# A change to a kernel

A Trainium2 kernel in raw Bass. Each change is traced through the code before it is run; then its result is given, and at the end why.

## The inputs

The reference program's inputs, by name, type and shape:

~~~text
L0_attn_X: float32 [4, 512, 512]
L0_attn_ln_w: float32 [512]
L0_attn_ln_b: float32 [512]
L0_attn_W_in: float32 [512, 1536]
L0_attn_W_out: float32 [512, 512]
L0_ffn_gate_w: float32 [512, 64]
L0_ffn_bias: float32 [64]
L0_ffn_w_gate: float32 [64, 512, 192]
L0_ffn_w_up: float32 [64, 512, 192]
L0_ffn_w_down: float32 [64, 192, 512]
L0_ffn_ws_gate: float32 [512, 192]
L0_ffn_ws_up: float32 [512, 192]
L0_ffn_ws_down: float32 [192, 512]
~~~

## The kernel

This version passes the check below. Parts that the changes do not touch are left out, as marked.

~~~python
from contextlib import ExitStack
import concourse.bass as bass
import numpy as np
from concourse import mybir
F32 = mybir.dt.float32
F32R = mybir.dt.float32r
U32 = mybir.dt.uint32
ALU = mybir.AluOpType
ACT = mybir.ActivationFunctionType
AX = mybir.AxisListType.X
D = 512
T = 2048
NT = 16
B = 4
S = 512
NH = 16
DH = 32
E = 64
K = 6
F = 192
FH = 96
CAP = 96
NG = 8
KG = 4
ROW = D + E
EPS = 1e-5
BIG = 3.0e38
KB = 1024
NR, NB = 6, 6
NU = 4 * B
R_MASK, R_V8, R_GT, R_EQ, R_KEY = 14, 15, 16, 20, 21
R_GTT, R_REST, R_SEL, R_SELW, R_WTS = 1, 2, 3, 4, 5
NP = 8
C_ID, C_LM, C_IE, C_TK, C_N = 0, 128, 192, 256, 272
def shape_constants():
# ... lines 36 to 49 left out
    return c, (np.tile(r, (4, 1, 1)) * np.sqrt(1.0 / np.sqrt(DH))).astype(np.float32)
def loaded(f, x, n):
    q, r = x // 2, x // 2 % NR
    times = (E // 2 - 1 - r) // NR + 1
    return 16 * n * (times * f.n + q // NR + 1)
def macaron_kernel(nc, X_in, ln_w, ln_b, W_in, W_out, gate_w, bias, w_gate, w_up, w_down,
# ... lines 56 to 58 left out
    with ExitStack() as ctx:
        base = 16 * 1024 + 128
        names = {}
        def at(name, off, shape, dt=F32):
            names[name] = names.get(name, 0) + 1
            return nc.alloc_sbuf_tensor_at(f"{name}_{names[name]}", shape, dt, offset=base + off)
        def sem(name):
            return ctx.enter_context(nc.semaphore(name))
        X = at("X", 0, [128, NT, D])
        cst = at("cst", 32 * KB, [128, C_N])
# ... lines 69 to 71 left out
        ident = cst[:, C_ID:C_ID + 128]
        ps = [ctx.enter_context(nc.psum_tensor(f"ps{i}", [128, 2, 512], F32)) for i in range(4)]
        def bank(i):
            return ps[i // 2][:, i % 2, :]
# ... lines 76 to 79 left out
        s_aw, s_rp, s_wo = sem("s_aw"), sem("s_rp"), sem("s_wo")
        ya_d, yb_d, yc_d = [nc.dram_tensor(n, [T, D], F32, kind="Internal").ap() for n in ("ya_d", "yb_d", "yc_d")]
        wp_d = nc.dram_tensor("wp_d", [128, 2, 4, 3 * D], F32, kind="Internal").ap()
        AW = 156 * KB
        wqk = at("wqk", AW, [128, 2, 4, 2, 128], F32R)
        wv = [at("wv", AW + 16 * KB, [128, 4, D], F32R), at("wv", 131 * KB, [128, 4, D], F32R)]
        wout = at("wout", AW + 24 * KB, [128, 4, D])
        rp = at("rp", AW + 32 * KB, [128, 2, S])
        AT = 35 * KB
        St = [at("St", AT + 16 * KB * j, [98, 2, 4, S], F32R) for j in range(3)]
        xT = [at("xT", AT + 48 * KB + 8 * KB * j, [128, 4, S], F32R) for j in range(2)]
        V = [at("V", AT + 64 * KB + 8 * KB * j, [128, 4, D]) for j in range(2)]
        PT = [at("PT", AT + 80 * KB + 2 * KB * j, [128, S]) for j in range(NP)]
        Y1 = at("Y1", AT + 16 * KB, [128, NT, D])
        HL = at("HL", AT + 104 * KB, [128, 4, S], F32R)
        o = AW + 36 * KB
        cT = [at("cT", AT + 112 * KB + 2 * KB * j, [128, S]) for j in range(4)] + [at("cT", o + 12 * KB, [128, S])]
        mh = at("mh", o, [4, 2, S], F32R)
        t2 = at("t2", o + 4 * KB, [128, 2, S])
        ZH = [at("ZH", o + 8 * KB + 2 * KB * j, [128, D]) for j in range(2)]
# ... lines 100 to 102 left out
        Ln, Ls = [at("Ln", o + 64 * (j + 1), [128, 4, 4]) for j in range(2)]
# ... lines 104 to 107 left out
        OP, NM = [at("sm", o + 608 + 64 * j, [128, NT]) for j in range(2)]
        VEa, SQa, TMa = [at("sm", AW + 48 * KB + 128 * j, [128, 2, NT]) for j in range(3)]
        def hi(k):
            return HL[:, 1 + k, :]
        def lo(k):
            return HL[:, 3 * k, :].bitcast(F32)
        s_y0 = [sem(f"s_y0{i}") for i in range(4)]
        s_yx = [sem(f"s_yx{g}") for g in range(4)]
        s_st = [[sem(f"s_st{j}_{h}") for h in range(4)] for j in range(3)]
        s_m = [sem(f"s_m{j}") for j in range(3)]
        a_ones, a_add = sem("a_ones"), sem("a_add")
        a_bs, a_mv, a_ve, a_sq, a_rs, a_stat = [sem("a_" + x) for x in ("bs", "mv", "ve", "sq", "rs", "stat")]
        a_zh, a_xz, a_tt, a_xF, a_xh, a_xT = [sem("a_" + x) for x in ("zh", "xz", "tt", "xF", "xh", "xT")]
        a_Vmm, a_V, a_P, a_shuf, a_rot, a_cos, a_qk = [sem("a_" + x) for x in ("Vmm", "V", "P", "shuf", "rot", "cos", "qk")]
        a_hi, a_lo, a_sc, a_max, a_den, a_log, a_lse = [sem("a_" + x) for x in ("hi", "lo", "sc", "max", "den", "log", "lse")]
        a_rows, a_mhh, a_mhl = [sem("a_" + x) for x in ("rows", "mhh", "mhl")]
        a_ST, a_exp, a_pv, a_dr, a_O, a_x2 = [sem("a_" + x) for x in ("ST", "exp", "pv", "dr", "O", "x2")]
        wf = [at("wf", (66 + 12 * c) * KB, [128, 3 * D], F32R) for c in range(4)]
# ... lines 126 to 142 left out
        class Ffn:
            def __init__(f, n, y, ring_at, gw_at, ws_at, A1, A2):
# ... lines 145 to 153 left out
                if n == 0:
                    XM = at("XM", A2 + 20 * KB, [128, 4, D])
# ... lines 156 to 187 left out
                f.xn_d = nc.dram_tensor(f"xn_d{n}", [T, ROW], F32, kind="Internal").ap()
                f.roots = [(0, 4), (4, 8), (8, 12), (12, 16)] if n == 0 else [(0, 12), (12, 16)]
            def rooted(f, i):
                return 20 * f.n + 5 * (1 + [lo <= i < hi for lo, hi in f.roots].index(True))
        f1 = Ffn(0, (ya_d, yb_d), [(g, g + 12) for g in (46, 64, 82, 100, 0, 166)], 35, 36, 118, 158)
        f2 = Ffn(1, (o_rows, yc_d), [(36, 48), (107, 119), (125, 137), (143, 18), (0, 12), (165, 177)], 66, 56, 67, 157)
        def stored(e, f, i):
            n = len(f.xn)
            e.wait_ge(s_xn[i % n], 32 * f.n + 16 * (i // n + 1))
        def scattered(e, f, x):
            e.wait_ge(s_out[x % 2], 16 * (E // 2 * f.n + x // 2 + 1))
        has = {}
        turned = []
        def turn(e, who, empty, value):
            has[who] = (len(turned) + 1) % 2
            if len(turned) >= 2:
                e.wait_ge(*turned[-2])
            turned.append((empty, value))
            return bank(has[who])
        def pe_tile(e, f, i):
            e.wait_ge(f_xn, 16 * f.n + i + 1)
            if f.n == 0 and i == 0:
                e.wait_ge(s_c, 32)
            bk = turn(e, (f.n, "xT", i), f_xT, 16 * f.n + i + 1)
            for c in range(4):
                t = e.transpose(bk[:, 128 * c:128 * c + 128], f.xn[i % len(f.xn)][:, 128 * c:128 * c + 128], ident)
            t.then_inc(f_tr, 1)
        def pe_logits(e, f, i):
            e.wait_ge(f_xT, 16 * f.n + i + 1)
            if i == 0:
                e.wait_ge(s_gw, 16 * (f.n + 1))
            for c in range(4):
                t = e.matmul(bank(4 + i // 8)[:, 64 * (i % 8):64 * (i % 8) + 64],
                             f.xnT[:, c, 128 * i:128 * i + 128], f.gw[:, c, :], start=(c == 0), stop=(c == 3))
            if i == NT - 1:
                t.then_inc(f_lg, 1)
# ... lines 224 to 244 left out
        def pe_shared_down(e, f, gq, js=range(4)):
            for j in js:
                i = 4 * gq + j
                if i >= 2:
                    e.wait_ge(f_shc, 16 * f.n + i - 1)
                else:
                    e.wait_ge(f_xT, 16 * f.n + NT)
                e.wait_ge(f_hs, 4 * f.n + gq + 1)
                h = f.hTs[gq % 2]
                e.matmul(bank(i % 2), h[:, 0, 128 * j:128 * j + 128], f.wsd[:, 0, :], start=True, stop=False)
                e.matmul(bank(i % 2), h[0:64, 1, 128 * j:128 * j + 128], f.wsd[0:64, 1, :], start=False, stop=True).then_inc(f_dn, 1)
        def pe_keys(e, f):
            P1 = f.R[2][:, :, :].rearrange("p i e -> p (i e)")
            e.wait_ge(f_step, 21 * f.n + R_KEY)
            e.wait_ge(f_hs, 4 * f.n + (3 if f.n else 2))
            for i in range(8):
                t = e.transpose(bank(4 + i // 4)[:, 128 * (i % 4):128 * (i % 4) + 128], P1[:, 128 * i:128 * i + 128], ident)
            t.then_inc(f_kT, 1)
        def pe_first(e, f):
            e.wait_ge(f_fst, f.n + 1)
            e.transpose(bank(4)[0:CAP, 0:E], f.first[:, :], cst[0:E, C_ID:C_ID + E]).then_inc(f_fT, 1)
# ... lines 266 to 290 left out
        def pe_turned(e, f, x):
            e.wait_ge(s_buf[f.n][x % NB], 16 * (x // NB + 1))
            if x >= 2:
                e.wait_ge(f_bTs, 64 * f.n + x - 1)
            else:
                e.wait_ge(f_shc, 16 * f.n + NT)
            for c in range(4):
                t = e.transpose(bank(x % 2)[:, CAP * c:CAP * c + CAP], f.buf[x % NB][:, 128 * c:128 * c + 128],
                                cst[0:CAP, C_ID:C_ID + CAP])
            t.then_inc(f_bT, 1)
# ... lines 301 to 332 left out
        def pe_experts(e, f):
            for st in range(E // 2 + 2):
                if st < E // 2:
                    for x in (2 * st, 2 * st + 1):
                        pe_turned(e, f, x)
                if 0 <= st - 1 < E // 2:
                    pe_gate_up(e, f, st - 1)
                if st >= 2:
                    pe_down(e, f, st - 2)
        parts = ((0, 0), (0, 1), (1, 0))
        def pe_atile(e, i):
            e.wait_ge(a_zh, i + 1)
            bk = turn(e, ("xF", i), a_xF, i + 1)
            for c in range(4):
                t = e.transpose(bk[:, 128 * c:128 * c + 128], ZH[i % 2][:, c:D:4], ident)
            t.then_inc(a_tt, 1)
        def pe_value(e, i, third):
            j = i % 4
            if third == 0:
                e.wait_ge(a_xT, i + 1)
                if i == 0:
                    e.wait_ge(s_aw, 32)
                turn(e, ("V", i), a_V, i + 1)
            bk = bank(has["V", i])
            for n in range(4 * third, 4 * third + 4):
                c, (x, y) = n // 3, parts[n % 3]
                t = e.matmul(bk, xT[y][:, c, 128 * j:128 * j + 128], wv[x][:, c, :], start=(n == 0), stop=(n == 11))
            if third == 2:
                t.then_inc(a_Vmm, 1)
# ... lines 362 to 374 left out
        def pe_scores(e, u, j):
            d, hl, qt = St[u % 3], j // 4, j % 4
            n = 16 * u + j
            if qt == 0:
                e.wait_ge(s_st[u % 3][hl], 48 * (u // 3 + 1))
            if n >= 3:
                e.wait_ge(a_den, n - 2)
            e.matmul(bank((4, 5, 7)[n % 3]), d[0:96, 0, hl, 128 * qt:128 * qt + 128], d[0:96, 1, hl, :],
                     start=True, stop=True).then_inc(a_sc, 1)
        def pe_rows(e, u):
            e.wait_ge(a_lse, u + 1)
            bk = turn(e, ("mh", u), a_mhl, u + 1)
            for qt in range(4):
                t = e.transpose(bk[0:4, 128 * qt:128 * qt + 128], Ls[:, qt, :], ident)
            t.then_inc(a_rows, 1)
        def pe_expo(e, u, j):
            d, hl, kt = St[u % 3], j % 4, j // 4
            n = 16 * u + j
            if j == 0:
                for h in range(4):
                    e.wait_ge(s_st[u % 3][h], 48 * (u // 3 + 1))
                e.wait_ge(s_m[u % 3], 32 * (u // 3 + 1))
                e.wait_ge(a_ones, 3)
            if n >= 2:
                e.wait_ge(a_exp, n - 1)
            e.matmul(bank(2 + j % 2), d[0:98, 1, hl, 128 * kt:128 * kt + 128], d[0:98, 0, hl, :],
                     start=True, stop=True).then_inc(a_ST, 1)
        def pe_weigh(e, u, kt):
            b = u // 4
            e.wait_ge(a_V, 4 * b + kt + 1)
            if kt == 0 and u:
                e.wait_ge(a_dr, u)
            for hl in range(4):
                n = 16 * u + 4 * kt + hl
                h = 4 * (u % 4) + hl
                e.wait_ge(a_exp, n + 1)
                t = e.matmul(bank(6)[32 * hl:32 * hl + 32, :], V[b % 2][:, kt, DH * h:DH * h + DH], PT[n % NP][:, :],
                             start=(kt == 0), stop=(kt == 3), tile_position=(0, 32 * hl), skip_group_check=True)
            t.then_inc(a_pv, 1)
# ... lines 414 to 423 left out
                t = e.matmul(bk, cT[(4 * b + c) % 5][:, 128 * j:128 * j + 128], wout[:, c, :], start=(c == 0), stop=(c == 3))
            if 3 in cs:
                t.then_inc(a_O, 1)
        S_AT, T_AT, H_AT = (5, 8), (6, 10), (7, 9, 11, 13)
        FIRST, SECOND = (7, 8, 9), (11, 12, 13)
        MOMENTS = {6: (0, 1), 7: (2, 3), 10: (4, 5), 11: (6, 7), 14: (8, 9, 10, 11)}
        def new_tiles(u):
            return (2 * u + 4, 2 * u + 5) if u in (0, 1) else (u + 6,) if 1 < u and u + 6 < NT else ()
        def new_halves(u):
            return u + 3 if u > 0 and u % 4 == 1 and u + 3 < NT else None
        def new_values(u):
            v = u + 2 if u > 0 and u % 4 == 2 else u + 3 if u > 0 and u % 4 == 3 else None
            return v if v is not None and v < NT else None
        def result_of(u, h):
            return u - 4 - u % 4 + 2 * (u % 4) + h if 4 <= u < NU and u % 4 < 2 else None
        def scores_at(j):
            return [s for s in range(16) if (j == 0 or s * 13 > 16 * (j - 1)) and s * 13 <= 16 * j]
        def pe_attention(e):
            for i in range(4):
                pe_atile(e, i)
            for u in range(-2, NU + 1):
                now, nxt, far, back = 0 <= u < NU, 0 <= u + 1 < NU, 0 <= u + 2 < NU, 0 <= u - 1 < NU
                new, val = new_tiles(u), new_values(u)
                if u == NU:
                    pe_logits(e, f2, 11)
                for j in range(16):
                    if u == NU - 1 and 2 <= j < 14:
                        pe_tile(e, f2, j - 2)
                        if j > 2:
                            pe_logits(e, f2, j - 3)
                    if nxt:
                        for s in scores_at(j):
                            pe_scores(e, u + 1, s)
                    if now and j >= 3:
                        pe_expo(e, u, j - 3)
                    if back and j < 3:
                        pe_expo(e, u - 1, j + 13)
                    if far and j < 6:
                        pe_project(e, u + 2, j // 3, j % 3)
                    if u == -2 and j in (8, 9):
                        for third in range(3):
                            pe_value(e, j - 8, third)
                    if u == -1 and 8 <= j < 14:
                        pe_value(e, (j - 2) // 3, (j - 2) % 3)
                    if back and j == 6:
                        pe_weigh(e, u - 1, 3)
                    if u == NU and j == 6:
                        e.wait_ge(a_exp, 16 * NU)
                        pe_shared_up(e, f2, 0, (0,))
                    if j in T_AT[:len(new)]:
                        pe_atile(e, new[T_AT.index(j)])
                    for h, at_ in ((0, FIRST), (1, SECOND)):
                        if j in at_:
                            third = at_.index(j)
                            if val is not None:
                                pe_value(e, val + h, third)
                            if result_of(u, h) is not None:
                                pe_result(e, result_of(u, h), ((0, 1), (2,), (3,))[third])
                    if now and j == 10:
                        pe_weigh(e, u, 0)
                    if now and j == 14:
                        pe_weigh(e, u, 1)
                    if now and j == 15:
                        pe_weigh(e, u, 2)
                    if nxt and j == 15:
                        pe_rows(e, u + 1)
                    if u == NU and j in (8, 10, 12, 14):
                        pe_result(e, u - 4 + (j - 8) // 2)
# ... lines 492 to 513 left out
        def act_root(e, f, k):
            g = slice(*f.roots[k])
            e.wait_ge(f_ve, 4 * f.n + k + 1)
            e.activation(f.SQ[:, g], f.VE[:, g], ACT.Sqrt).then_inc(f_sq, 1)
        def act_tile(e, f, i):
            e.wait_ge(f_tr, 16 * f.n + i + 1)
            if f.n and i == 0:
                e.wait_ge(a_ST, 16 * (NU - 1))
                e.wait_ge(a_Vmm, NT)
                e.wait_ge(a_P, 2 * NU)
            e.copy(f.xnT[:, :, 128 * i:128 * i + 128],
                   bank(has[f.n, "xT", i]).rearrange("p (c t) -> p c t", c=4)).then_inc(f_xT, 1)
        def act_shared_silu(e, f, gq):
            e.wait_ge(f_up, 4 * f.n + gq + 1)
            if gq:
                e.wait_ge(f_hs, 4 * f.n + gq)
            e.activation(f.sgs[:, :, :], ps[f.ups[gq][0] // 2][:, :, :], ACT.Silu).then_inc(f_si, 1)
        def act_shared_down(e, f, gq, js=range(4)):
            for j in js:
                i = 4 * gq + j
                e.wait_ge(f_dn, 16 * f.n + i + 1)
                if i < 4:
                    stored(e, f, NT - len(f.xn) + i)
                else:
                    e.wait_ge(s_ys[i % 4], 64 * f.n + 16 * (i // 4))
                e.activation(f.XN[:, i % 4, :], bank(i % 2), ACT.Copy, scale=0.5).then_inc(f_shc, 1)
                e.wait_ge(f_shc, 16 * f.n + i + 1)
                e.dma_start(f.y[1][128 * i:128 * i + 128, :], f.XN[:, i % 4, :]).then_inc(s_ys[i % 4], 16)
        def act_route(e, f):
            SC, W = f.R[0][:, :, :], f.R[5][:, :, :]
# ... lines 544 to 568 left out
                if q >= 0:
                    e.wait_ge(f_gu, 64 * f.n + 2 * q + 1)
                    if q >= 2:
                        e.wait_ge(f_h, 32 * f.n + q - 1)
                    e.activation(f.sg[q % 2][:, :], ps[1 + q % 2 * 2][:, 0, 0:3 * CAP], ACT.Silu).then_inc(f_sg, 1)
        def act_stats(e, k):
            g = slice(0, 4) if k == 0 else slice(4, NT)
            e.wait_ge(a_ve, 2 * k + 2)
            e.activation(SQa[:, :, g], VEa[:, :, g], ACT.Sqrt).then_inc(a_sq, 1)
        def act_atile(e, i):
            e.wait_ge(a_tt, i + 1)
            if i == 0:
                e.wait_ge(s_ln, 32)
            if i >= 4:
                e.wait_ge(a_xT, i - 3)
            for c in range(4):
                t = e.activation(xF[i % 4][:, c, :], bank(has["xF", i])[:, 128 * c:128 * c + 128], ACT.Identity,
                                 bias=lnb[:, c:c + 1], scale=lnw[:, c:c + 1])
            t.then_inc(a_xF, 1)
        def act_split(e, u, k):
            e.wait_ge(a_qk, 2 * u + k + 1)
            if k == 0 and u:
                for h in range(4):
                    e.wait_ge(s_st[(u - 1) % 3][h], 48 * ((u - 1) // 3 + 1))
            e.copy(hi(k), lo(k)).then_inc(a_hi, 1)
        def act_scores(e, u, j):
            hl, qt = j // 4, j % 4
            n = 16 * u + j
            bk = bank((4, 5, 7)[n % 3])
            e.wait_ge(a_max, n + 1)
            e.activation(bk, bk, ACT.Exp, bias=Mx[:, qt, hl:hl + 1], accum_out=Dn[:, qt, hl:hl + 1]).then_inc(a_den, 1)
        def act_log(e, u):
            e.wait_ge(a_den, 16 * u + 16)
            if u:
                e.wait_ge(a_lse, u)
            e.activation(Ln[:, :, :], Dn[:, :, :], ACT.Ln).then_inc(a_log, 1)
        def act_expo(e, u, j):
            n = 16 * u + j
            e.wait_ge(a_ST, n + 1)
            if n >= NP:
                e.wait_ge(a_pv, (n - NP) // 4 + 1)
            e.activation(PT[n % NP][:, :], bank(2 + j % 2), ACT.Exp).then_inc(a_exp, 1)
        def act_attention(e):
            e.preload_act_table(ACT.Sqrt)
            act_stats(e, 0)
            for i in range(4):
                act_atile(e, i)
            for u in range(-2, NU + 1):
                now, nxt, far, back = 0 <= u < NU, 0 <= u + 1 < NU, 0 <= u + 2 < NU, 0 <= u - 1 < NU
                new = new_tiles(u)
                if u == NU - 1:
                    act_root(e, f2, 0)
                for j in range(16):
                    if u == NU - 1 and 2 <= j < 14:
                        act_tile(e, f2, j - 2)
                    if now and j >= 3:
                        act_expo(e, u, j - 3)
                    if back and j < 3:
                        act_expo(e, u - 1, j + 13)
                    if nxt:
                        for s in scores_at(j):
                            act_scores(e, u + 1, s)
                    if far and j in S_AT:
                        act_split(e, u + 2, S_AT.index(j))
                    if u == -2 and j == 9:
                        act_stats(e, 1)
                        e.preload_act_table_set("natural_log_exp_and_others")
                    if j in T_AT[:len(new)]:
                        act_atile(e, new[T_AT.index(j)])
                    if nxt and j == 14:
                        act_log(e, u + 1)
        def act(e):
            e.dma_start(cst[:, :], consts).then_inc(s_c, 16)
            e.dma_start(biasb[:, :], bias.partition_broadcast(128)).then_inc(s_c, 16)
            e.dma_start(lnw[:, :], ln_w.rearrange("(p c) -> p c", c=4)).then_inc(s_ln, 16)
# ... lines 644 to 663 left out
            act_experts(e, f2)
        def newton(e, VE, SQ, RS, TM, sq, at_sq, rs, k):
            e.wait_ge(sq, at_sq)
            e.reciprocal(RS, SQ).then_inc(rs, 1)
            e.wait_ge(rs, k + 1)
            e.tensor_tensor(TM, RS, RS, ALU.mult).then_inc(rs, 1)
            e.wait_ge(rs, k + 2)
            e.tensor_tensor(TM, TM, VE, ALU.mult).then_inc(rs, 1)
            e.wait_ge(rs, k + 3)
            e.tensor_scalar(TM, TM, -0.5, 1.5, ALU.mult, ALU.add).then_inc(rs, 1)
            e.wait_ge(rs, k + 4)
            e.tensor_tensor(RS, RS, TM, ALU.mult).then_inc(rs, 1)
        def dve_moments(e, f, i):
            if f.n == 0:
                if i % 4 == 0:
                    e.wait_ge(s_x[i // 4], 16)
            else:
                e.wait_ge(a_x2, i + 1)
            e.bn_stats(f.BS[:, i, :], X[:, i, :]).then_inc(f_bs, 1)
            e.wait_ge(f_bs, 16 * f.n + i + 1)
            e.bn_aggr(f.MV[:, i, :], f.BS[:, i, :]).then_inc(f_mv, 1)
        def dve_root(e, f, k):
            lo_, hi_ = f.roots[k]
            g = slice(lo_, hi_)
            e.wait_ge(f_mv, 16 * f.n + hi_)
            e.tensor_scalar(f.VE[:, g], f.MV[:, g, 1], EPS, None, ALU.add).then_inc(f_ve, 1)
            newton(e, f.VE[:, g], f.SQ[:, g], f.RS[:, g], f.TM[:, g], f_sq, 4 * f.n + k + 1, f_rs, 20 * f.n + 5 * k)
        def dve_tile(e, f, i):
            e.wait_ge(f_rs, f.rooted(i))
            n = len(f.xn)
            if i >= n:
                e.wait_ge(f_xT, 16 * f.n + i - n + 1)
                stored(e, f, i - n)
            e.tensor_scalar(f.xn[i % n].rearrange("p (c q) -> p c q", c=4), X[:, i, :].rearrange("p (q c) -> p c q", c=4),
                            f.MV[:, i, 0:1], f.RS[:, i:i + 1], ALU.subtract, ALU.mult).then_inc(f_xn, 1)
        def dve_shared_mul(e, f, gq):
            e.wait_ge(f_si, 4 * f.n + gq + 1)
            if gq == 1:
                e.wait_ge(f_step, 21 * f.n + R_MASK)
            if gq >= 2:
                e.wait_ge(f_dn, 16 * f.n + 4 * (gq - 1))
            bg, br, bu = f.ups[gq]
            e.tensor_tensor(f.hTs[gq % 2][:, 0, :], f.sgs[:, 0, :], bank(bu), ALU.mult)
            e.tensor_tensor(f.hTs[gq % 2][0:64, 1, :], f.sgs[0:64, 1, :], bank(br)[64:128, :], ALU.mult).then_inc(f_hs, 1)
        def dve_route(e, f):
            SC, SB, P1, P2, SEL, W, P3 = [r[:, :, :] for r in f.R]
            def flat(ap):
                return ap.rearrange("p i e -> p (i e)")
            def grp(ap):
                return ap.rearrange("p i (g j) -> p (i g) j", j=8)
            def bE(ap):
                return ap.unsqueeze(2).to_broadcast([128, NT, E])
            def cE(o):
                return cst[:, o:o + 64].unsqueeze(1).to_broadcast([128, NT, E])
            def part(ap, o, m, j):
                return flat(ap)[:, o:o + m * j].rearrange("p (m j) -> p m j", j=j)
# ... lines 720 to 751 left out
            def r4(ap):
                return ap.rearrange("p i (g j) -> p i g j", j=NG)
# ... lines 754 to 797 left out
            for r in range(CAP // 8):
# ... lines 799 to 805 left out
                if r == 5:
                    e.wait_ge(f_pst, 5 * f.n + R_SELW)
                    e.tensor_reduce(f.den[:, :], P2, AX, ALU.add).then_inc(f_dens, 1)
                    e.wait_ge(f_dens, 3 * f.n + 1)
                    e.reciprocal(f.den[:, :], f.den[:, :]).then_inc(f_dens, 1)
# ... lines 811 to 823 left out
            e.scalar_tensor_tensor(out=f.tok[:, :], in0=f.tokf[:, :], scalar=float(T), in1=bank(4)[0:CAP, 0:E],
                                   op0=ALU.add, op1=ALU.subtract).then_inc(f_tokd, 1)
        def dve_experts(e, f):
            for q in range(E // 2 + 1):
# ... lines 828 to 836 left out
                        e.wait_ge(f_gt, 64 * f.n + x + 1)
                        if x >= 4:
                            scattered(e, f, x - 4)
                        e.tensor_scalar(f.osb[x % 4][:, :], bank(4 + x % 2)[0:CAP, :], f.gt[:, x % 8:x % 8 + 1],
                                        None, ALU.mult).then_inc(f_ev, 1)
        def dve_stat(e, i):
            if i < 4:
                e.wait_ge(s_y0[i], 32)
                e.tensor_tensor(X[:, i, :], X[:, i, :], Y1[:, i, :], ALU.add).then_inc(a_add, 1)
            else:
                e.wait_ge(a_mv, i - 3)
            e.wait_ge(a_add, i + 1)
            e.bn_stats(BSa[:, i % 4, :], X[:, i, :]).then_inc(a_bs, 1)
            e.wait_ge(a_bs, i + 1)
            e.bn_aggr(MVa[:, i, :], BSa[:, i % 4, :]).then_inc(a_mv, 1)
        def dve_norms(e, k):
            g = slice(*((0, 4), (4, NT))[k])
            e.wait_ge(a_mv, (4, NT)[k])
            e.tensor_scalar(VEa[:, 0, g], MVa[:, g, 1], EPS, None, ALU.add).then_inc(a_ve, 1)
            e.tensor_scalar(VEa[:, 1, g], MVa[:, g, 1], 1.0 + EPS, EPS * EPS, ALU.mult, ALU.add).then_inc(a_ve, 1)
            newton(e, VEa[:, :, g], SQa[:, :, g], RSa[:, :, g], TMa[:, :, g], a_sq, k + 1, a_rs, 5 * k)
            e.wait_ge(a_rs, 5 * k + 5)
            e.tensor_scalar(OP[:, g], RSa[:, 0, g], 1.0, None, ALU.add).then_inc(a_stat, 1)
            e.scalar_tensor_tensor(out=NM[:, g], in0=MVa[:, g, 0], scalar=-1.0, in1=RSa[:, 0, g],
                                   op0=ALU.mult, op1=ALU.mult).then_inc(a_stat, 1)
        def dve_center(e, i):
            e.wait_ge(a_stat, 2 if i < 4 else 4)
            if i >= 2:
                e.wait_ge(a_tt, i - 1)
            e.tensor_scalar(ZH[i % 2][:, :], X[:, i, :], MVa[:, i, 0:1], RSa[:, 1, i:i + 1], ALU.subtract, ALU.mult).then_inc(a_zh, 1)
        def dve_halve(e, i):
            b, cols = i // 4, slice(128 * (i % 4), 128 * (i % 4) + 128)
            if b and i % 4 == 0:
                e.wait_ge(a_P, 8 * b)
                e.wait_ge(a_Vmm, 4 * b)
            e.wait_ge(a_xF, i + 1)
            e.tensor_copy(xT[0][:, :, cols], xF[i % 4][:, :, :]).then_inc(a_xh, 1)
            e.wait_ge(a_xh, i + 1)
            e.tensor_tensor(xT[1][:, :, cols], xF[i % 4][:, :, :], xT[0][:, :, cols].bitcast(F32), ALU.subtract).then_inc(a_xT, 1)
        def dve_value(e, i):
            b, j = i // 4, i % 4
            e.wait_ge(a_Vmm, i + 1)
            if b >= 2 and j == 0:
                e.wait_ge(a_pv, 4 * (4 * b - 5) + 4)
            e.tensor_copy(V[b % 2][:, j, :], bank(has["V", i])).then_inc(a_V, 1)
        def dve_project(e, u, k):
            bk = bank(has["P", u, k])
            e.wait_ge(a_P, 2 * u + k + 1)
            if u:
                e.wait_ge(a_qk, 2 * (u - 1) + k + 1)
            e.stream_shuffle(t2[:, k, :], bk, [i ^ 1 for i in range(32)]).then_inc(a_shuf, 1)
            if u == 0 and k == 0:
                e.wait_ge(s_rp, 16)
            if u and k == 0:
                for h in range(4):
                    e.wait_ge(s_st[(u - 1) % 3][h], 48 * ((u - 1) // 3 + 1))
            e.tensor_tensor(lo(k), bk, rp[:, 0, :], ALU.mult).then_inc(a_cos, 1)
        def dve_scores(e, u, j):
            hl, qt = j // 4, j % 4
            n = 16 * u + j
            e.wait_ge(a_sc, n + 1)
            if j == 0 and u:
                e.wait_ge(a_lse, u)
                e.wait_ge(a_den, 16 * u)
            e.tensor_reduce(Mx[:, qt, hl:hl + 1], bank((4, 5, 7)[n % 3]), AX, ALU.max, negate=True).then_inc(a_max, 1)
        def dve_lse(e, u):
            e.wait_ge(a_log, u + 1)
            if u:
                e.wait_ge(a_rows, u)
            e.tensor_tensor(Ls[:, :, :], Mx[:, :, :], Ln[:, :, :], ALU.subtract).then_inc(a_lse, 1)
        def dve_drain(e, u):
            e.wait_ge(a_pv, 4 * u + 4)
            if u >= 5:
                e.wait_ge(a_O, 4 * ((u - 5) // 4 + 1))
            e.tensor_copy(cT[u % 5][:, :], bank(6)).then_inc(a_dr, 1)
        def dve_rows(e, u):
            e.wait_ge(a_rows, u + 1)
            if u:
                e.wait_ge(s_m[(u - 1) % 3], 32 * ((u - 1) // 3 + 1))
            e.tensor_copy(mh[:, 0, :], bank(has["mh", u])[0:4, :]).then_inc(a_mhh, 1)
            e.wait_ge(a_mhh, u + 1)
            e.tensor_tensor(mh[:, 1, :], bank(has["mh", u])[0:4, :], mh[:, 0, :].bitcast(F32), ALU.subtract).then_inc(a_mhl, 1)
        def dve_result(e, i):
            e.wait_ge(a_O, i + 1)
            if i % 4 == 0:
                e.wait_ge(a_xz, i + 4)
            e.tensor_tensor(X[:, i, :], X[:, i, :], bank(has["x2", i]), ALU.add).then_inc(a_x2, 1)
        def dve_attention(e):
            for i in range(4):
# ... lines 926 to 932 left out
            for u in range(-2, NU + 1):
# ... lines 934 to 937 left out
                for j in range(16):
# ... lines 939 to 946 left out
                        dve_lse(e, u + 1)
                    if back and j == 7:
                        dve_drain(e, u - 1)
                    if far and j in (3, 6):
                        dve_project(e, u + 2, (3, 6).index(j))
                    if u == -2 and j == 7:
                        for i in range(4, 12):
                            dve_stat(e, i)
                    if u == -2 and j in (8, 9):
                        dve_value(e, j - 8)
                    if u == -1 and j in (11, 14):
                        dve_value(e, (j - 5) // 3)
                    if j == 3:
                        for i in MOMENTS.get(u, ()):
                            dve_moments(e, f2, i)
                    if val is not None and j in (10, 14):
                        dve_value(e, val + (10, 14).index(j))
                    if j in (10, 14) and result_of(u, (10, 14).index(j)) is not None:
                        dve_result(e, result_of(u, (10, 14).index(j)))
                    if j + 1 in T_AT[:len(new)]:
                        dve_center(e, new[T_AT.index(j + 1)])
                    if u == -2 and j == 9:
                        for i in range(12, NT):
                            dve_stat(e, i)
                        dve_norms(e, 1)
                    if new_halves(u) is not None and j in H_AT:
                        dve_halve(e, new_halves(u) + H_AT.index(j))
                    if u == NU and j in (8, 10, 12, 14):
                        dve_result(e, u - 4 + (j - 8) // 2)
                        dve_moments(e, f2, u - 4 + (j - 8) // 2)
        def dve(e):
# ... lines 978 to 997 left out
        def gather(e, f, x):
# ... lines 999 to 1007 left out
            e.indirect_dma_start(out=f.buf[x % NB][:, :], out_offset=None, in_=f.xn_d,
                                 in_offset=bass.IndirectOffsetOnAxis(ap=f.tok[:, x:x + 1], axis=0),
                                 bounds_check=T - 1, oob_is_err=True).then_inc(s_buf[f.n][x % NB], 16)
        def pool_route(e, f):
            SC, SB, P1, P2, SEL, W, P3 = [r[:, :, :] for r in f.R]
# ... lines 1013 to 1015 left out
            e.wait_ge(f_pst, 5 * f.n + R_GTT)
            e.tensor_tensor(W, W, tk, ALU.add).then_inc(f_pst, 1)
            e.wait_ge(f_step, 21 * f.n + R_EQ)
            e.tensor_tensor(SEL, P2, P3, ALU.add).then_inc(f_pst, 1)
            e.wait_ge(f_pst, 5 * f.n + R_SEL)
            e.wait_ge(f_step, 21 * f.n + R_KEY)
# ... lines 1022 to 1026 left out
        def pool_experts(e, f):
            for st in range(E + 4):
# ... lines 1029 to 1041 left out
                e.indirect_dma_start(out=f.y[x % 2], out_offset=bass.IndirectOffsetOnAxis(ap=f.tok[:, x:x + 1], axis=0),
                                     in_=f.osb[x % 4][:, :], in_offset=None, bounds_check=T - 1, oob_is_err=True,
                                     compute_op=ALU.add).then_inc(s_out[x % 2], 16)
        def pool_project(e, u, k):
            e.wait_ge(a_shuf, 2 * u + k + 1)
            if u == 0 and k == 0:
                e.wait_ge(s_rp, 16)
            e.tensor_tensor(t2[:, k, :], t2[:, k, :], rp[:, 1, :], ALU.mult).then_inc(a_rot, 1)
            e.wait_ge(a_rot, 2 * u + k + 1)
            e.wait_ge(a_cos, 2 * u + k + 1)
            e.tensor_tensor(lo(k), lo(k), t2[:, k, :], ALU.add).then_inc(a_qk, 1)
        def pool_split(e, u, k):
            e.wait_ge(a_hi, 2 * u + k + 1)
            e.tensor_tensor(HL[:, 3 * k, :], lo(k), hi(k).bitcast(F32), ALU.subtract).then_inc(a_lo, 1)
        def pool_residual(e, i):
            e.wait_ge(a_zh, i + 1)
            e.tensor_scalar(X[:, i, :], X[:, i, :], OP[:, i:i + 1], NM[:, i:i + 1], ALU.mult, ALU.add).then_inc(a_xz, 1)
        def pool_attention(e):
            e.memset(St[0][96:98, 1, :, :].bitcast(F32), 1.0).then_inc(a_ones, 1)
            e.wait_ge(a_ones, 1)
            e.wait_ge(a_add, 4)
            for i in range(4, NT):
                if i % 4 == 0:
                    e.wait_ge(s_yx[i // 4], 32)
                e.tensor_tensor(X[:, i, :], X[:, i, :], Y1[:, i, :], ALU.add).then_inc(a_add, 1)
                if i == 11:
                    e.wait_ge(a_add, 12)
                    for k in range(2):
                        pool_project(e, 0, k)
                    for k in range(2):
                        pool_split(e, 0, k)
            e.wait_ge(a_add, NT)
            for j in range(1, 3):
                e.memset(St[j][96:98, 1, :, :].bitcast(F32), 1.0).then_inc(a_ones, 1)
            e.wait_ge(a_ones, 3)
            for u in range(-2, NU + 1):
                far = 0 <= u + 2 < NU
                new = new_tiles(u)
                for j in range(16):
                    if far and j in (3, 6) and u > -2:
                        pool_project(e, u + 2, (3, 6).index(j))
                    if far and j in S_AT and u > -2:
                        pool_split(e, u + 2, S_AT.index(j))
                    if u == -2 and j == 9:
                        for i in range(4):
                            pool_residual(e, i)
                    if j - 14 in range(len(new)):
                        pool_residual(e, new[j - 14])
        def pool(e):
            pool_route(e, f1)
# ... lines 1092 to 1103 left out
        def load(e, f, q):
            gu, wd = f.ring[q % NR]
            x = slice(2 * q, 2 * q + 2)
            e.dma_start(gu[:, 0::2, :, :], w_gate[x].rearrange("x (p c) f -> p x c f", c=4)).then_inc(s_gu[q % NR], 16)
            e.dma_start(gu[:, 1::2, :, :], w_up[x].rearrange("x (p c) f -> p x c f", c=4)).then_inc(s_gu[q % NR], 16)
            e.dma_start(wd[:, :, :], w_down[x].rearrange("x (p j) h -> (x p) j h", j=3)).then_inc(s_dn[q % NR], 16)
        def keep(e, f, g):
            e.dma_start(f.y[0][512 * g:512 * g + 512, :].rearrange("(i p) d -> p i d", p=128), X[:, 4 * g:4 * g + 4, :]).then_inc(s_y, 16)
        def load_router(e, f):
            e.dma_start(f.gw[:, :, :], gate_w.rearrange("(p c) n -> p c n", c=4)).then_inc(s_gw, 16)
        def load_shared(e, f):
            e.dma_start(f.wsgu[:, 0, :, :], ws_gate.rearrange("(p c) n -> p c n", c=4)).then_inc(s_fw, 16)
            e.dma_start(f.wsgu[:, 1, :, :], ws_up.rearrange("(p c) n -> p c n", c=4)).then_inc(s_fw, 16)
            e.dma_start(f.wsd[:, 0, :], ws_down[0:128, :]).then_inc(s_fw, 16)
            e.dma_start(f.wsd[0:64, 1, :], ws_down[128:F, :]).then_inc(s_fw, 16)
        def store_xn(e, f, i):
            e.wait_ge(f_xn, 16 * f.n + i + 1)
            e.dma_start(f.xn_d[128 * i:128 * i + 128, 0:D], f.xn[i % len(f.xn)]).then_inc(s_xn[i % len(f.xn)], 16)
        def sp_experts(e, f):
            e.wait_ge(f_kT, f.n + 1)
            e.wait_ge(s_w, 16 * f.n + 16)
            load(e, f, NR - 1)
            for q in range(NR, E // 2):
                e.wait_ge(f_d, 64 * f.n + 2 * (q - NR) + 2)
                load(e, f, q)
        def store_parts(e):
            for c in range(4):
                e.wait_ge(w_lo, c + 1)
                for a, src in enumerate((wh[c], wf[c])):
                    e.dma_start(wp_d[:, a, c, :], src[:, :].bitcast(F32)).then_inc(s_wd, 16)
        def fetch(e, u):
            for k in range(2):
                o = D * k + 128 * (u % 4)
                e.dma_start(wqk[:, :, :, k, :].bitcast(F32).rearrange("p a c n -> p (a c) n"),
                            wp_d[:, :, :, o:o + 128].rearrange("p a c n -> p (a c) n")).then_inc(s_wqk, 16)
        def again(e, g):
            for y, x in ((ya_d, X), (yb_d, Y1)):
                e.dma_start(x[:, 4 * g:4 * g + 4, :], y[512 * g:512 * g + 512, :].rearrange("(i p) d -> p i d", p=128)).then_inc(s_yx[g], 16)
        def stack(e, u):
            e.wait_ge(a_lo, 2 * u + 2)
            if u >= 3:
                e.wait_ge(a_ST, 16 * (u - 2))
            for j in range(4):
                for s_, x in enumerate((slice(1, 3), slice(1, 4, 2), slice(0, 3, 2))):
                    e.dma_start(St[u % 3][32 * s_:32 * s_ + 32, :, j, :].bitcast(F32),
                                HL[32 * j:32 * j + 32, x, :].bitcast(F32)).then_inc(s_st[u % 3][j], 16)
        def fill(e, u):
            e.wait_ge(a_mhl, u + 1)
            if u >= 3:
                e.wait_ge(a_ST, 16 * (u - 2))
            for j in range(2):
                e.dma_start(St[u % 3][96 + j:97 + j, 0, :, :].bitcast(F32), mh[:, j, :].bitcast(F32)).then_inc(s_m[u % 3], 16)
        def sp_attention(e):
            for i in range(4):
                for y, x in ((ya_d, X), (yb_d, Y1)):
                    e.dma_start(x[:, i, :], y[128 * i:128 * i + 128, :]).then_inc(s_y0[i], 16)
            fetch(e, 0)
            e.dma_start(rp[:, :, :], rope).then_inc(s_rp, 16)
            again(e, 1)
            again(e, 2)
            again(e, 3)
            for k in range(2):
                e.dma_start(wv[k][:, :, :].bitcast(F32), wp_d[:, k, :, 2 * D:3 * D]).then_inc(s_aw, 16)
            e.dma_start(wout[:, :, :], W_out.rearrange("(c p) n -> p c n", c=4)).then_inc(s_wo, 16)
            for u in range(-2, NU + 1):
                if u == NU - 1:
                    e.wait_ge(a_ST, 16 * (NU - 1))
                    load_router(e, f2)
                    load_shared(e, f2)
                for j in range(16):
                    if u == NU - 1 and 2 <= j < 14:
                        store_xn(e, f2, j - 2)
                    if j == 6 and u + 3 < NU:
                        e.wait_ge(a_P, 2 * (u + 2) + 2)
                        fetch(e, u + 3)
                    if j == 8 and 0 <= u + 2 < NU:
                        stack(e, u + 2)
                    if j == 0 and 0 <= u < NU:
                        fill(e, u)
                    if j == 15 and u >= 4 and u % 4 == 1:
                        e.wait_ge(a_x2, u - 1)
                        keep(e, f2, (u - 5) // 4)
            e.wait_ge(a_x2, NT)
            keep(e, f2, 3)
# ... lines 1188 to 1226 left out
_INS = ["L0_attn_X", "L0_attn_ln_w", "L0_attn_ln_b", "L0_attn_W_in", "L0_attn_W_out", "L0_ffn_gate_w", "L0_ffn_bias",
        "L0_ffn_w_gate", "L0_ffn_w_up", "L0_ffn_w_down", "L0_ffn_ws_gate", "L0_ffn_ws_up", "L0_ffn_ws_down"]
def kernel(**inputs):
# ... lines 1230 to 1235 left out
    for n, a in given.items():
        arrays["in_" + n] = a
        args.append(nc.dram_tensor("in_" + n, a.shape, mybir.dt.from_np(a.dtype), kind="ExternalInput").ap())
    args.append(nc.dram_tensor("out_0", (B, S, D), F32, kind="ExternalOutput").ap())
# ... lines 1240 to 1243 left out
~~~

## The check

Each version is built for the chip and then run in the instruction-level simulator with its race detector on. The run must end, and the outputs must be finite and agree with the reference within bounds. A version can fail by a data race, a semaphore race, a deadlock, NaN or inf, wrong values, a read of memory that it has not written, or a refusal by the build. The simulator fills memory that was never written with NaN and refuses most reads of bytes that still belong to an earlier tile.

## Change 1, to the kernel above

~~~diff
--- before.py
+++ after.py
@@ -116,7 +116,7 @@
         s_st = [[sem(f"s_st{j}_{h}") for h in range(4)] for j in range(3)]
         s_m = [sem(f"s_m{j}") for j in range(3)]
         a_ones, a_add = sem("a_ones"), sem("a_add")
-        a_bs, a_mv, a_ve, a_sq, a_rs, a_stat = [sem("a_" + x) for x in ("bs", "mv", "ve", "sq", "rs", "stat")]
+        a_bs, a_mv, a_ve, a_ln, a_sq, a_rs, a_stat = [sem("a_" + x) for x in ("bs", "mv", "ve", "ln", "sq", "rs", "stat")]
         a_zh, a_xz, a_tt, a_xF, a_xh, a_xT = [sem("a_" + x) for x in ("zh", "xz", "tt", "xF", "xh", "xT")]
         a_Vmm, a_V, a_P, a_shuf, a_rot, a_cos, a_qk = [sem("a_" + x) for x in ("Vmm", "V", "P", "shuf", "rot", "cos", "qk")]
         a_hi, a_lo, a_sc, a_max, a_den, a_log, a_lse = [sem("a_" + x) for x in ("hi", "lo", "sc", "max", "den", "log", "lse")]
@@ -394,7 +394,7 @@
                 for h in range(4):
                     e.wait_ge(s_st[u % 3][h], 48 * (u // 3 + 1))
                 e.wait_ge(s_m[u % 3], 32 * (u // 3 + 1))
-                e.wait_ge(a_ones, 3)
+                e.wait_ge(a_ones, min(u, 2) + 1)
             if n >= 2:
                 e.wait_ge(a_exp, n - 1)
             e.matmul(bank(2 + j % 2), d[0:98, 1, hl, 128 * kt:128 * kt + 128], d[0:98, 0, hl, :],
@@ -427,6 +427,8 @@
         S_AT, T_AT, H_AT = (5, 8), (6, 10), (7, 9, 11, 13)
         FIRST, SECOND = (7, 8, 9), (11, 12, 13)
         MOMENTS = {6: (0, 1), 7: (2, 3), 10: (4, 5), 11: (6, 7), 14: (8, 9, 10, 11)}
+        NORMS = ((-1, 15), (1, 4), (4, 4))
+        STATS = {0: 8, 3: 12}
         def new_tiles(u):
             return (2 * u + 4, 2 * u + 5) if u in (0, 1) else (u + 6,) if 1 < u and u + 6 < NT else ()
         def new_halves(u):
@@ -438,9 +440,14 @@
             return u - 4 - u % 4 + 2 * (u % 4) + h if 4 <= u < NU and u % 4 < 2 else None
         def scores_at(j):
             return [s for s in range(16) if (j == 0 or s * 13 > 16 * (j - 1)) and s * 13 <= 16 * j]
+        def pe_warm(e, n):
+            for _ in range(n):
+                e.matmul(bank(7)[:, 0:C_N], ident, cst[:, :], start=True, stop=True)
         def pe_attention(e):
+            pe_warm(e, 22)
             for i in range(4):
                 pe_atile(e, i)
+                pe_warm(e, 2 if i < 3 else 5)
             for u in range(-2, NU + 1):
                 now, nxt, far, back = 0 <= u < NU, 0 <= u + 1 < NU, 0 <= u + 2 < NU, 0 <= u - 1 < NU
                 new, val = new_tiles(u), new_values(u)
@@ -463,6 +470,8 @@
                     if u == -2 and j in (8, 9):
                         for third in range(3):
                             pe_value(e, j - 8, third)
+                    if u == -2 and j == 15:
+                        pe_warm(e, 6)
                     if u == -1 and 8 <= j < 14:
                         pe_value(e, (j - 2) // 3, (j - 2) % 3)
                     if back and j == 6:
@@ -572,9 +581,11 @@
                         e.wait_ge(f_h, 32 * f.n + q - 1)
                     e.activation(f.sg[q % 2][:, :], ps[1 + q % 2 * 2][:, 0, 0:3 * CAP], ACT.Silu).then_inc(f_sg, 1)
         def act_stats(e, k):
-            g = slice(0, 4) if k == 0 else slice(4, NT)
+            g = slice(4 * k, 4 * k + 4)
             e.wait_ge(a_ve, 2 * k + 2)
-            e.activation(SQa[:, :, g], VEa[:, :, g], ACT.Sqrt).then_inc(a_sq, 1)
+            e.activation(SQa[:, :, g], VEa[:, :, g], ACT.Ln).then_inc(a_ln, 1)
+            e.wait_ge(a_ln, k + 1)
+            e.activation(SQa[:, :, g], SQa[:, :, g], ACT.Exp, scale=0.5).then_inc(a_sq, 1)
         def act_atile(e, i):
             e.wait_ge(a_tt, i + 1)
             if i == 0:
@@ -608,8 +619,14 @@
             if n >= NP:
                 e.wait_ge(a_pv, (n - NP) // 4 + 1)
             e.activation(PT[n % NP][:, :], bank(2 + j % 2), ACT.Exp).then_inc(a_exp, 1)
+        def fill(e, u):
+            e.wait_ge(a_mhl, u + 1)
+            if u >= 3:
+                e.wait_ge(a_ST, 16 * (u - 2))
+            for j in range(2):
+                e.dma_start(St[u % 3][96 + j:97 + j, 0, :, :].bitcast(F32), mh[:, j, :].bitcast(F32)).then_inc(s_m[u % 3], 16)
         def act_attention(e):
-            e.preload_act_table(ACT.Sqrt)
+            e.preload_act_table_set("natural_log_exp_and_others")
             act_stats(e, 0)
             for i in range(4):
                 act_atile(e, i)
@@ -630,9 +647,10 @@
                             act_scores(e, u + 1, s)
                     if far and j in S_AT:
                         act_split(e, u + 2, S_AT.index(j))
-                    if u == -2 and j == 9:
-                        act_stats(e, 1)
-                        e.preload_act_table_set("natural_log_exp_and_others")
+                    if (u, j) in NORMS:
+                        act_stats(e, 1 + NORMS.index((u, j)))
+                    if u == 0 and j == 1:
+                        fill(e, 0)
                     if j in T_AT[:len(new)]:
                         act_atile(e, new[T_AT.index(j)])
                     if nxt and j == 14:
@@ -840,18 +858,21 @@
                         e.tensor_scalar(f.osb[x % 4][:, :], bank(4 + x % 2)[0:CAP, :], f.gt[:, x % 8:x % 8 + 1],
                                         None, ALU.mult).then_inc(f_ev, 1)
         def dve_stat(e, i):
-            if i < 4:
-                e.wait_ge(s_y0[i], 32)
+            if i < 8:
+                if i < 4:
+                    e.wait_ge(s_y0[i], 32)
+                elif i == 4:
+                    e.wait_ge(s_yx[1], 32)
                 e.tensor_tensor(X[:, i, :], X[:, i, :], Y1[:, i, :], ALU.add).then_inc(a_add, 1)
-            else:
+            if i >= 4:
                 e.wait_ge(a_mv, i - 3)
             e.wait_ge(a_add, i + 1)
             e.bn_stats(BSa[:, i % 4, :], X[:, i, :]).then_inc(a_bs, 1)
             e.wait_ge(a_bs, i + 1)
             e.bn_aggr(MVa[:, i, :], BSa[:, i % 4, :]).then_inc(a_mv, 1)
         def dve_norms(e, k):
-            g = slice(*((0, 4), (4, NT))[k])
-            e.wait_ge(a_mv, (4, NT)[k])
+            g = slice(4 * k, 4 * k + 4)
+            e.wait_ge(a_mv, 4 * k + 4)
             e.tensor_scalar(VEa[:, 0, g], MVa[:, g, 1], EPS, None, ALU.add).then_inc(a_ve, 1)
             e.tensor_scalar(VEa[:, 1, g], MVa[:, g, 1], 1.0 + EPS, EPS * EPS, ALU.mult, ALU.add).then_inc(a_ve, 1)
             newton(e, VEa[:, :, g], SQa[:, :, g], RSa[:, :, g], TMa[:, :, g], a_sq, k + 1, a_rs, 5 * k)
@@ -860,7 +881,7 @@
             e.scalar_tensor_tensor(out=NM[:, g], in0=MVa[:, g, 0], scalar=-1.0, in1=RSa[:, 0, g],
                                    op0=ALU.mult, op1=ALU.mult).then_inc(a_stat, 1)
         def dve_center(e, i):
-            e.wait_ge(a_stat, 2 if i < 4 else 4)
+            e.wait_ge(a_stat, 2 * (i // 4) + 2)
             if i >= 2:
                 e.wait_ge(a_tt, i - 1)
             e.tensor_scalar(ZH[i % 2][:, :], X[:, i, :], MVa[:, i, 0:1], RSa[:, 1, i:i + 1], ALU.subtract, ALU.mult).then_inc(a_zh, 1)
@@ -950,8 +971,12 @@
                     if far and j in (3, 6):
                         dve_project(e, u + 2, (3, 6).index(j))
                     if u == -2 and j == 7:
-                        for i in range(4, 12):
+                        for i in range(4, 8):
                             dve_stat(e, i)
+                    if u in STATS and j in (1, 4, 8, 12):
+                        dve_stat(e, STATS[u] + (1, 4, 8, 12).index(j))
+                    if (u, j) in NORMS:
+                        dve_norms(e, 1 + NORMS.index((u, j)))
                     if u == -2 and j in (8, 9):
                         dve_value(e, j - 8)
                     if u == -1 and j in (11, 14):
@@ -965,10 +990,6 @@
                         dve_result(e, result_of(u, (10, 14).index(j)))
                     if j + 1 in T_AT[:len(new)]:
                         dve_center(e, new[T_AT.index(j + 1)])
-                    if u == -2 and j == 9:
-                        for i in range(12, NT):
-                            dve_stat(e, i)
-                        dve_norms(e, 1)
                     if new_halves(u) is not None and j in H_AT:
                         dve_halve(e, new_halves(u) + H_AT.index(j))
                     if u == NU and j in (8, 10, 12, 14):
@@ -1056,24 +1077,21 @@
         def pool_residual(e, i):
             e.wait_ge(a_zh, i + 1)
             e.tensor_scalar(X[:, i, :], X[:, i, :], OP[:, i:i + 1], NM[:, i:i + 1], ALU.mult, ALU.add).then_inc(a_xz, 1)
+        def pool_add(e, i):
+            if i % 4 == 0:
+                e.wait_ge(s_yx[i // 4], 32)
+            e.tensor_tensor(X[:, i, :], X[:, i, :], Y1[:, i, :], ALU.add).then_inc(a_add, 1)
         def pool_attention(e):
             e.memset(St[0][96:98, 1, :, :].bitcast(F32), 1.0).then_inc(a_ones, 1)
             e.wait_ge(a_ones, 1)
-            e.wait_ge(a_add, 4)
-            for i in range(4, NT):
-                if i % 4 == 0:
-                    e.wait_ge(s_yx[i // 4], 32)
-                e.tensor_tensor(X[:, i, :], X[:, i, :], Y1[:, i, :], ALU.add).then_inc(a_add, 1)
-                if i == 11:
-                    e.wait_ge(a_add, 12)
-                    for k in range(2):
-                        pool_project(e, 0, k)
-                    for k in range(2):
-                        pool_split(e, 0, k)
-            e.wait_ge(a_add, NT)
-            for j in range(1, 3):
-                e.memset(St[j][96:98, 1, :, :].bitcast(F32), 1.0).then_inc(a_ones, 1)
-            e.wait_ge(a_ones, 3)
+            for k in range(2):
+                pool_project(e, 0, k)
+            for k in range(2):
+                pool_split(e, 0, k)
+            e.wait_ge(a_lo, 2)
+            e.wait_ge(a_add, 8)
+            e.memset(St[1][96:98, 1, :, :].bitcast(F32), 1.0).then_inc(a_ones, 1)
+            e.wait_ge(a_ones, 2)
             for u in range(-2, NU + 1):
                 far = 0 <= u + 2 < NU
                 new = new_tiles(u)
@@ -1082,7 +1100,12 @@
                         pool_project(e, u + 2, (3, 6).index(j))
                     if far and j in S_AT and u > -2:
                         pool_split(e, u + 2, S_AT.index(j))
-                    if u == -2 and j == 9:
+                    if u == -1 and j == 10:
+                        for i in range(8, NT):
+                            pool_add(e, i)
+                        e.wait_ge(a_add, NT)
+                        e.memset(St[2][96:98, 1, :, :].bitcast(F32), 1.0).then_inc(a_ones, 1)
+                        e.wait_ge(a_ones, 3)
                         for i in range(4):
                             pool_residual(e, i)
                     if j - 14 in range(len(new)):
@@ -1147,23 +1170,17 @@
                 for s_, x in enumerate((slice(1, 3), slice(1, 4, 2), slice(0, 3, 2))):
                     e.dma_start(St[u % 3][32 * s_:32 * s_ + 32, :, j, :].bitcast(F32),
                                 HL[32 * j:32 * j + 32, x, :].bitcast(F32)).then_inc(s_st[u % 3][j], 16)
-        def fill(e, u):
-            e.wait_ge(a_mhl, u + 1)
-            if u >= 3:
-                e.wait_ge(a_ST, 16 * (u - 2))
-            for j in range(2):
-                e.dma_start(St[u % 3][96 + j:97 + j, 0, :, :].bitcast(F32), mh[:, j, :].bitcast(F32)).then_inc(s_m[u % 3], 16)
         def sp_attention(e):
             for i in range(4):
                 for y, x in ((ya_d, X), (yb_d, Y1)):
                     e.dma_start(x[:, i, :], y[128 * i:128 * i + 128, :]).then_inc(s_y0[i], 16)
             fetch(e, 0)
             e.dma_start(rp[:, :, :], rope).then_inc(s_rp, 16)
+            for k in range(2):
+                e.dma_start(wv[k][:, :, :].bitcast(F32), wp_d[:, k, :, 2 * D:3 * D]).then_inc(s_aw, 16)
             again(e, 1)
             again(e, 2)
             again(e, 3)
-            for k in range(2):
-                e.dma_start(wv[k][:, :, :].bitcast(F32), wp_d[:, k, :, 2 * D:3 * D]).then_inc(s_aw, 16)
             e.dma_start(wout[:, :, :], W_out.rearrange("(c p) n -> p c n", c=4)).then_inc(s_wo, 16)
             for u in range(-2, NU + 1):
                 if u == NU - 1:
@@ -1178,7 +1195,7 @@
                         fetch(e, u + 3)
                     if j == 8 and 0 <= u + 2 < NU:
                         stack(e, u + 2)
-                    if j == 0 and 0 <= u < NU:
+                    if j == 0 and 0 < u < NU:
                         fill(e, u)
                     if j == 15 and u >= 4 and u % 4 == 1:
                         e.wait_ge(a_x2, u - 1)
~~~

### Trace

1. The hunks, in order.
- A semaphore `a_ln` is added.
- `pe_expo` waits for `min(u, 2) + 1` on `a_ones` instead of 3.
- Tables `NORMS` and `STATS` are added.
- `pe_warm` writes bank 7 columns 0 to 271 from `ident` and `cst`. Its counts are 22, then 2, 2, 2, 5, then 6 at (u, j) = (-2, 15).
- `act_stats` works on four tiles per k, and Sqrt becomes Ln then Exp through `SQa`.
- `fill` moves up; ACT issues `fill(0)` at (0, 1), SP keeps u > 0.
- The natural-log-exp set is preloaded at the start.
- `dve_stat` adds tiles 4 to 7 on DVE; `dve_norms`, `dve_center` and the schedule go by groups of four.
- Pool does project and split of unit 0 first, memsets `St[1]`, and at (-1, 10) adds tiles 8 to 15, memsets `St[2]` and runs residuals 0 to 3.
- SP loads `wv` before `again`.

2. `pe_warm` operands: both are fp32 in SBUF; output is 128 partitions by 272 columns, 1088 bytes, inside one 2 KiB bank. `cst` is filled whole by `e.dma_start(cst[:, :], consts)`, and PE already waited `s_c` at 32 in `pe_tile` for layer 0.

3. Does a warm matmul meet another engine in bank 7? The Trainium skill's PSUM page makes two engines in one bank and quadrant a collision. The printed FFN1 user nearby is `ps[1 + q % 2 * 2]`: q = 31 takes banks 6 and 7. Its product feeds `pe_down`, which is issued last in `pe_experts`; the wait inside `pe_down` is left out, but that matmul must consume the product. In attention, bank 7 belongs to scores with n % 3 = 2. The first is n = 2, issued at u = -1, after the six warms at (-2, 15) on the same PE queue; the TensorE page says matmuls start and complete in program order. `start=True` there overwrites the warm data. `turn` only uses banks 0 and 1 and is not called by `pe_warm`, so `has` is unchanged.

4. Y1 against St, in bytes. `Y1` spans AT+16 to AT+48 KiB, 2 KiB per tile: tiles 0-7 lie under `St[1]`, tiles 8-15 under `St[2]`. Pool's memset of `St[1]` follows `e.wait_ge(a_add, 8)`, which DVE reaches only after reading `Y1` 0-7, themselves waited through `s_y0` and `s_yx[1]`. SP's `stack(1)` waits `a_lo` >= 4, which Pool posts in the loop after that wait. `stack(2)` waits `a_lo` >= 6; Pool passes the adds, `a_add` = 16 and the `St[2]` memset at (-1, 10) before the unit 2 splits at u = 0. Both overlays are ordered.

5. Can PE read ones not yet written? Unit 0 reads `St[0]` with `a_ones` >= 1; unit 1 reads `St[1]` with 2; unit 2 onward waits 3. Pool waits each value before posting the next, so the count names the buffer.

6. `a_add` has two incrementing engines. DVE posts 1 to 8, Pool waits 8 and then posts 9 to 16. `dve_stat(8)` waits 9, `dve_stat(15)` waits 16. No two posts are concurrent. `again` group 1 posts 32 on `s_yx[1]`, waited by DVE at i = 4; groups 2 and 3 are waited by `pool_add` at i = 8 and 12.

7. Statistics now live longer: does something overwrite them? `VEa`, `SQa`, `TMa` start at AW+48 KiB and take 384 bytes. `cT[4]` is at o+12 KiB = AW+48 KiB, the same bytes. `cT[4]` is first written by `dve_drain(4)`, at u = 5, j = 7. The last `dve_norms` is k = 3 at (4, 4). ACT's reads of `VEa` and writes of `SQa` end before `a_sq` = 4, which newton waits; the last `TMa` read is covered by `e.wait_ge(a_rs, 5 * k + 5)`. The drain comes later on DVE, so this overlap is safe. Placement of `BSa`, `MVa` and `RSa` is left out; `MVa` and `RSa` were already used late by `dve_center`.

8. Counts for the groups. Group 1: tiles 4-7 at (-2, 7), norms at (-1, 15), `center(4)` at (0, 5) waits `a_stat` 4. Group 2: tiles 8-11 at u = 0, norms at (1, 4) waits `a_mv` 12, `center(8)` at (2, 5) waits 6. Group 3: tiles 12-15 at u = 3, norms at (4, 4), `center(12)` at u = 6 waits 8. Every producer precedes. `BSa` slot reuse keeps `a_mv` >= i - 3.

9. Could ACT and DVE block each other in these places? At (-1, 15) ACT has already issued `act_log` at j = 14, and all scores end by j = 13; it then waits `a_ve` 4, which DVE posts needing only `a_mv` 8. At (1, 4) and (4, 4) ACT runs `act_scores` for that j before the stats, so DVE's scores, which precede its norms, are supplied. DVE at (0, 1) waits for Pool's adds; Pool there needs splits of unit 1 (ACT at j = 5, 8 of u = -1) and `a_zh` up to 4, matched by the PE prelude tiles. Pool's early `pool_project(0, k)` needs `a_shuf` from DVE at (-2, 3) and (-2, 6), neither of which depends on Pool. `pool_split` needs ACT at j = 5, 8, which needs `a_qk`, posted before. No cycle.

10. `fill(0)` on ACT waits `a_mhl` 1. PE issues `pe_rows(0)` at (-1, 15). The place of `dve_rows` is left out. ACT has done scores s = 0, 1 of unit 1, so `a_den` can be 18 and PE may issue scores through n = 19 before its exponent matmul at j = 3 waits; DVE is not starved before j = 4. Unit 0's exponent matmuls start at j = 3 and need `s_m[0]` = 32, so the rows should be early. `s_m[0]` is next raised by SP's `fill(3)`, after `a_ST` >= 16 and `a_mhl` >= 4; PE and `dve_rows(1)` have both passed 32 by then. The two queues' increments are ordered.

11. Numbers: `exp(0.5 * ln v)` is sqrt(v), with v at least about EPS² = 1e-10, so finite. The Ln result is waited by `a_ln` k + 1 before the in-place Exp. One Newton step refines the root. The ScalarE page lists a set holding both exp and ln, so the preload fits; the `act_root` Sqrt late on is unchanged.

12. `wv` moved: `fetch(0)` already reads `wp_d` above it, and no wait stands between the old and new places. `wv[1]` at 131 to 139 KiB misses X, `Y1` and PT, which ends at 131. No ordering is lost.

13. The semaphore total cannot be formed, since many declarations are left out; growth is one.

14. Weighing: no printed line yields a fault. The riskiest new access is the late use of `VEa`/`SQa`/`TMa` under `cT[4]`, closed by norms at (4, 4) ending on `a_rs` before the drain at (5, 7). Residual doubt sits in the unseen place of `dve_rows` and in `pe_down`'s unseen wait. The forecast is a pass.

Verdict before the run: it passes the check (chance of passing: 88 in 100).

### Result

The version passed the check.

## Why change 1 passed

A near version failed with a data race:

~~~text
RaceCondition: Single-core race (core 0)
WRITE(St_2_60) without proper synchronization with prior op READ(Y1_1_74) which is DVE instruction #306, but this WRITE is only synchronized with DVE instructions through #305.
Prior Instruction I-12404 : DVE TensorTensor wait:S[s_yx1]>=32 out=[dt.float32@X_1_49_set+2048:[[8192, 128], [1, 512]]] in=[dt.float32@X_1_49_set+2048:[[8192, 128], [1, 512]], dt.float32@Y1_1_74_set+2048:[[8192, 128], [1, 512]]] op=AluOpType.add  update:S[a_add]++1
Current Instruction I-14918 :  PL Memset wait:S[a_lo]>=2 out=[dt.float32@St_2_60_set+395264:[[4096, 2], [1, 2048]]] mode=Const constant=1065353216  update:S[a_ones]++1
~~~

From that version to this one:

~~~diff
--- before.py
+++ after.py
@@ -1090,7 +1090,7 @@
                 pool_split(e, 0, k)
             e.wait_ge(a_lo, 2)
-            for j in range(1, 3):
-                e.memset(St[j][96:98, 1, :, :].bitcast(F32), 1.0).then_inc(a_ones, 1)
-            e.wait_ge(a_ones, 3)
+            e.wait_ge(a_add, 8)
+            e.memset(St[1][96:98, 1, :, :].bitcast(F32), 1.0).then_inc(a_ones, 1)
+            e.wait_ge(a_ones, 2)
             for u in range(-2, NU + 1):
                 far = 0 <= u + 2 < NU
@@ -1104,4 +1104,7 @@
                         for i in range(8, NT):
                             pool_add(e, i)
+                        e.wait_ge(a_add, NT)
+                        e.memset(St[2][96:98, 1, :, :].bitcast(F32), 1.0).then_inc(a_ones, 1)
+                        e.wait_ge(a_ones, 3)
                         for i in range(4):
                             pool_residual(e, i)
~~~

The place most easily broken is the overlay of `St` on `Y1`. `Y1` starts at `AT + 16 * KB` with 2 KiB per tile, and the memset of `St[1][96:98, 1, :, :]` covers AT+24 to AT+32 KiB, which are tiles 4 to 7. In the earlier kernel Pool added tiles 4 to 15 itself and waited `e.wait_ge(a_add, NT)` before it wrote the ones into `St[1]` and `St[2]`.

The change gives tiles 4 to 7 to DVE and tiles 8 to 15 to a later point on Pool. The near version issued both memsets after only `e.wait_ge(a_lo, 2)`. Its message names the pair: DVE's read of `Y1` tile 4 (offset 2048 elements, I-12404, DVE #306) and Pool's memset of `St_2`, that is `St[1]` (I-14918), ordered only through #305.

This version puts `e.wait_ge(a_add, 8)` before that memset. DVE posts counts 1 to 8 and Pool posts none before that wait, so 8 means tiles 4 to 7 have been read. The `St[2]` memset, over tiles 12 to 15, moves behind `e.wait_ge(a_add, NT)`. The near version very likely had that fault too; not run beyond the first message. The rule comes from the code and the message: bytes shared by two names need a wait or an explicit drain that covers the last reader before another engine overwrites them.

On a chip. No chip run of this version is shown, and a pass in the simulator leaves that open.

The trace in hindsight. The forecast was right. Step 4 decided it: it laid `Y1` tiles 0-7 under `St[1]` and 8-15 under `St[2]`, and closed the first with `a_add` at 8 and the second with `a_add` at 16. Step 6 supports it by showing that the two incrementing engines never overlap. Step 14 names the `cT[4]` overlap as the riskiest access, while the near version broke at the memset of step 4. Step 3 rests on the unseen wait in `pe_down`, and steps 9 and 10 partly on unseen lines of `dve_attention`. The pass settles those doubts for the simulator alone.

To carry over. When reads of a buffer move to another engine or to a later point, find every write to bytes overlaid on it and check that its wait counts the last moved read.
